# A change to a kernel

A Trainium2 kernel in Tile for eight cores. Each change is traced through the code before it is run; then its result is given, and at the end why.

## The reference

~~~python
import numpy as np
import jax
import jax.numpy as jnp
def _softmax(x, axis=-1):
    return jax.nn.softmax(x, axis=axis)
def _gelu(x):
    return jax.nn.gelu(x, approximate=True)
def _silu(x):
    return jax.nn.silu(x)
def _sigmoid(x):
    return jax.nn.sigmoid(x)
def _layernorm(x, axis=-1, eps=1e-05):
    m = jnp.mean(x, axis=axis, keepdims=True)
    v = jnp.var(x, axis=axis, keepdims=True)
    return (x - m) / jnp.sqrt(v + eps)
def _scatter_add(tgt, idx, src, axis=0):
    return tgt.at[idx].add(src)
def _segment_sum(src, seg, n):
    return jax.ops.segment_sum(src, seg, n)
kernel_name = 'mk_seq_preln_d1_jaxref_r8_c1e600'
def setup_float32(seed: int=0):
    np.random.seed(seed)
    _w = jnp.asarray
    def _L0_attn_setup():
        import jax, jax.numpy as jnp
        import numpy as np
        import math
        N_HEADS = 16
        def _rope_tables(seq_len, head_dim):
            pos = jnp.arange(seq_len, dtype=jnp.float32)
            freqs = jnp.exp(jnp.arange(0, head_dim, 2, dtype=jnp.float32) * (-math.log(10000.0) / head_dim))
            angles = pos[:, None] * freqs[None, :]
            cos_emb = jnp.zeros((seq_len, head_dim), jnp.float32).at[:, 0::2].set(jnp.cos(angles))
            sin_emb = jnp.zeros((seq_len, head_dim), jnp.float32).at[:, 1::2].set(jnp.sin(angles))
            return (cos_emb, sin_emb)
        key = jax.random.key(0)
        ks = jax.random.split(key, 5)
        B, S, D = (2, 256, 128)
        scale = 1.0 / math.sqrt(D)
        return {'x': jax.random.normal(ks[0], (B, S, D), jnp.float32), 'Wq': jax.random.normal(ks[1], (D, D), jnp.float32) * scale, 'Wk': jax.random.normal(ks[2], (D, D), jnp.float32) * scale, 'Wv': jax.random.normal(ks[3], (D, D), jnp.float32) * scale, 'Wo': jax.random.normal(ks[4], (D, D), jnp.float32) * scale}
    _L0_attn_in = _L0_attn_setup()
    def _L0_ffn_setup():
        import jax, jax.numpy as jnp
        import numpy as np
        B, S, H, F, E = (4, 256, 128, 512, 8)
        key = jax.random.key(0)
        ks = jax.random.split(key, 8)
        s = 1.0 / np.sqrt(H)
        sf = 1.0 / np.sqrt(F)
        return {'x': jax.random.normal(ks[0], (B, S, H), jnp.float32), 'wr': jax.random.uniform(ks[1], (H, E), jnp.float32, -s, s), 'br': jax.random.uniform(ks[2], (E,), jnp.float32, -s, s), 'w1': jax.random.uniform(ks[3], (E, H, F), jnp.float32, -s, s), 'b1': jax.random.uniform(ks[4], (E, F), jnp.float32, -s, s), 'w2': jax.random.uniform(ks[5], (E, F, H), jnp.float32, -sf, sf), 'b2': jax.random.uniform(ks[6], (E, H), jnp.float32, -sf, sf)}
    _L0_ffn_in = _L0_ffn_setup()
    _d = {'L0_attn_x': _L0_attn_in['x'], 'L0_attn_Wq': _L0_attn_in['Wq'], 'L0_attn_Wk': _L0_attn_in['Wk'], 'L0_attn_Wv': _L0_attn_in['Wv'], 'L0_attn_Wo': _L0_attn_in['Wo'], 'L0_ffn_wr': _L0_ffn_in['wr'], 'L0_ffn_br': _L0_ffn_in['br'], 'L0_ffn_w1': _L0_ffn_in['w1'], 'L0_ffn_b1': _L0_ffn_in['b1'], 'L0_ffn_w2': _L0_ffn_in['w2'], 'L0_ffn_b2': _L0_ffn_in['b2']}
    _x0 = _d['L0_attn_x']
    _d['L0_attn_x'] = jax.random.normal(jax.random.fold_in(jax.random.key(0), 1), (4, 1024, 128), dtype=_x0.dtype)
    del _x0
    return _d
def reference_float32(L0_attn_x, L0_attn_Wq, L0_attn_Wk, L0_attn_Wv, L0_attn_Wo, L0_ffn_wr, L0_ffn_br, L0_ffn_w1, L0_ffn_b1, L0_ffn_w2, L0_ffn_b2):
    def _L0_attn_ref(x, Wq, Wk, Wv, Wo):
        import jax, jax.numpy as jnp
        import numpy as np
        import math
        N_HEADS = 16
        def _rope_tables(seq_len, head_dim):
            pos = jnp.arange(seq_len, dtype=jnp.float32)
            freqs = jnp.exp(jnp.arange(0, head_dim, 2, dtype=jnp.float32) * (-math.log(10000.0) / head_dim))
            angles = pos[:, None] * freqs[None, :]
            cos_emb = jnp.zeros((seq_len, head_dim), jnp.float32).at[:, 0::2].set(jnp.cos(angles))
            sin_emb = jnp.zeros((seq_len, head_dim), jnp.float32).at[:, 1::2].set(jnp.sin(angles))
            return (cos_emb, sin_emb)
        B, S, D = x.shape
        H = N_HEADS
        hd = D // H
        q = (x @ Wq.T).reshape(B, S, H, hd)
        k = (x @ Wk.T).reshape(B, S, H, hd)
        v = (x @ Wv.T).reshape(B, S, H, hd)
        cos_emb, sin_emb = _rope_tables(S, hd)
        cos = cos_emb[None, :, None, :]
        sin = sin_emb[None, :, None, :]
        q = q * cos - jnp.roll(q, 1, axis=-1) * sin
        k = k * cos - jnp.roll(k, 1, axis=-1) * sin
        q = q.transpose(0, 2, 1, 3)
        k = k.transpose(0, 2, 1, 3)
        v = v.transpose(0, 2, 1, 3)
        scores = jnp.einsum('bhqd,bhkd->bhqk', q, k) / math.sqrt(hd)
        attn = jax.nn.softmax(scores, axis=-1)
        ctx = jnp.einsum('bhqk,bhkd->bhqd', attn, v)
        ctx = ctx.transpose(0, 2, 1, 3).reshape(B, S, D)
        return ctx @ Wo.T
    def _L0_ffn_ref(x, wr, br, w1, b1, w2, b2):
        import jax, jax.numpy as jnp
        import numpy as np
        B, S, H, F, E = (4, 256, 128, 512, 8)
        scores = jnp.einsum('bsh,he->bse', x, wr) + br
        expert_id = jnp.argmax(scores, axis=-1)
        h = jnp.einsum('bsh,ehf->ebsf', x, w1) + b1[:, None, None, :]
        h = jax.nn.gelu(h, approximate=False)
        y = jnp.einsum('ebsf,efh->ebsh', h, w2) + b2[:, None, None, :]
        one_hot = jax.nn.one_hot(expert_id, E, dtype=x.dtype)
        out = jnp.einsum('ebsh,bse->bsh', y, one_hot)
        return out
    x = L0_attn_x
    x = x + _L0_attn_ref(_layernorm(x, axis=-1), L0_attn_Wq, L0_attn_Wk, L0_attn_Wv, L0_attn_Wo)
    x = x + _L0_ffn_ref(_layernorm(x, axis=-1), L0_ffn_wr, L0_ffn_br, L0_ffn_w1, L0_ffn_b1, L0_ffn_w2, L0_ffn_b2)
    return x
_drawn_inputs = setup_float32
def setup_float32(seed=0):
    import zlib
    import numpy as np
    out = dict(_drawn_inputs(seed))
    spreads = {}
    factors = {'L0_ffn_b1': 3.119}
    for name, (base, spread) in spreads.items():
        noise = np.random.default_rng([zlib.crc32(name.encode()), seed]).standard_normal(out[name].shape)
        drawn = base * np.exp(spread * noise) if base else spread * noise
        out[name] = jnp.asarray(drawn.astype(out[name].dtype))
    for name, factor in factors.items():
        out[name] = (out[name] * factor).astype(out[name].dtype)
    return out
def setup_inputs():
    return {k: jnp.asarray(v).astype(jnp.bfloat16) for k, v in setup_float32(0).items()}
def reference(**inputs):
    out = reference_float32(**{k: v.astype(jnp.float32) for k, v in inputs.items()})
    return jax.tree.map(lambda v: v.astype(jnp.bfloat16), out)
~~~

## The kernel

This version passes the check below. Lines that stand in the diff are not repeated here, as marked.

~~~python
import math
import ml_dtypes
import numpy as np
import concourse.bass as bass
from concourse import mybir
DT = mybir.dt
A = mybir.AluOpType
AF = mybir.ActivationFunctionType
AX = mybir.AxisListType.X
ENG = mybir.EngineType
BF, F32, F16 = DT.bfloat16, DT.float32, DT.float16
S, D, H, HD, E, F = 1024, 128, 16, 8, 8, 512
EPS = 1e-5
NT = 4
P = "L0_attn_"
G = "L0_ffn_"
def input_shard_spec():
    return {P + "x": (("core_a", "core_b"), None, None)}
def _tables():
    pos = np.arange(S, dtype=np.float64)
    fr = np.exp(np.arange(0, HD, 2, dtype=np.float64) * (-math.log(10000.0) / HD))
    ang = pos[:, None] * fr[None, :]
    t = np.zeros((2, 128, 512), np.float64)
    for half in range(2):
        for q in range(NT):
            tok = half * 512 + np.arange(128) * NT + q
            cols = q * 128 + np.arange(128)
            for j in range(4):
                for i in range(4):
                    t[half, 32 * j + 2 * i, cols] = np.cos(ang[tok, i])
                    t[half, 32 * j + 2 * i + 1, cols] = -np.sin(ang[tok, i])
                t[half, 32 * j + 8, cols] = 1.0
    sel = np.zeros((128, 512), np.float32)
    for h in range(H):
        g, j = divmod(h, 4)
        for r in range(8):
            sel[h * 8 + 2 * (r // 2), g * 128 + 32 * j + r] = 1.0
    ident = np.eye(128, dtype=np.float32)
    cb = np.concatenate([sel, ident], 1).astype(ml_dtypes.bfloat16)
    bcol = np.zeros((128, 1), np.float32)
    for j in range(4):
        bcol[32 * j + 8] = 1.0
    iota = np.tile(np.arange(8, dtype=np.float32)[None], (128, 1))
    cf = np.concatenate([bcol, iota, ident], 1).astype(np.float32)
    return t.astype(np.float16), cb, cf
def kernel(tc, ins, outs):
    nc = tc.nc
    tab_np, cb_np, cf_np = _tables()
    tab_d = nc.inline_tensor(tab_np, name="rope_tab")
    cb_d = nc.inline_tensor(cb_np, name="const_bf")
    cf_d = nc.inline_tensor(cf_np, name="const_f32")
    x_d = ins[P + "x"]
    out = outs[0]
    V = nc.vector
    with (
        tc.sbuf_pool(name="keep", bufs=1) as kp,
        tc.sbuf_pool(name="work", bufs=2) as wp,
        tc.sbuf_pool(name="pexp", bufs=4) as ep,
        tc.psum_pool(name="psc", bufs=2) as psc,
# ... lines 60 to 77 stand in the diff
        cb = kp.tile([128, 640], BF, name="cb")
        cf = kp.tile([128, 137], F32, name="cf")
        wqk = kp.tile([128, 2, 128], BF, name="wqk")
        wvo = kp.tile([128, 2, 128], BF, name="wvo")
        w1 = kp.tile([128, E, F], BF, name="w1")
        w2 = kp.tile([128, 4, E, 128], BF, name="w2")
        wr = kp.tile([128, E], BF, name="wr")
        br = kp.tile([1, E], BF, name="br")
        b1 = kp.tile([E, F], BF, name="b1")
        b2 = kp.tile([E, 128], BF, name="b2")
        xr = x_d[0].rearrange("(h p q) d -> h p q d", h=2, q=NT)
        hs = [half, 1 - half]
        sel, ident = cb[:, 0:512], cb[:, 512:640]
        bcol, iota8, identf = cf[:, 0:1], cf[:, 1:9], cf[:, 9:137]
        with tc.manual_schedule(engines={ENG.SP}):
            for s in range(2):
                nc.sync.dma_start(out=xo[:, 4 * s : 4 * s + 4, :], in_=xr[bass.ds(hs[s], 1)].squeeze(0))
            for s in range(2):
                nc.sync.dma_start(out=tab[:, s, :], in_=tab_d[bass.ds(hs[s], 1)].squeeze(0))
            nc.sync.dma_start(out=cf[:], in_=cf_d[:, :])
            nc.sync.dma_start(out=wvo[:, 1, :], in_=ins[P + "Wo"][:, :])
            nc.sync.dma_start(out=wr[:], in_=ins[G + "wr"][:, :])
            nc.sync.dma_start(out=br[:], in_=ins[G + "br"][:].unsqueeze(0))
            nc.sync.dma_start(out=b1[:], in_=ins[G + "b1"][:, :])
            nc.sync.dma_start(out=b2[:], in_=ins[G + "b2"][:, :])
            nc.sync.dma_start(out=w1[:], in_=ins[G + "w1"][:, :, :].rearrange("e h f -> h e f"))
            w2r = ins[G + "w2"][:, :, :].rearrange("e (c f) h -> c f e h", c=4)
            for c in range(4):
                nc.sync.dma_start(out=w2[:, c], in_=w2r[c])
        epsc = kp.tile([128, 1], F32, name="epsc")
        nc.gpsimd.memset(epsc[:], EPS)
        scr = kp.tile([128, 1], F32, name="scr")
        vsp = kp.tile([128, 8, H, 9], BF, name="vsp")
        nc.gpsimd.memset(vsp[:], 1.0)
        mhalf = kp.tile([128, 4], F32, name="mhalf")
        nc.gpsimd.memset(mhalf[:], -0.5)
        ones_f = kp.tile([1, 128], F32, name="ones_f")
        nc.gpsimd.memset(ones_f[:], 1.0)
        xnT = kp.tile([128, 8, 128], BF, name="xnT")
        xnTf = xnT[:].rearrange("p q t -> p (q t)")
        ksp = kp.tile([128, 4, 1024], BF, name="ksp")
        qsp = kp.tile([128, 4, 512], BF, name="qsp")
        wts = kp.tile([128, 2, 512], BF, name="wts")
# ... lines 121 to 141 stand in the diff
            nc.scalar.dma_start(out=wqk[:, 1, :], in_=ins[P + "Wk"][:, :])
            nc.scalar.dma_start(out=wvo[:, 0, :], in_=ins[P + "Wv"][:, :])
            nc.scalar.activation(scr[:], epsc[:], AF.Sqrt)
            pw = psc.tile([128, 3, 512], F32, name="sc")
            for m in range(2):
                nc.tensor.matmul(pw[:, m, :], lhsT=wqk[:, m, :], rhs=sel, start=True, stop=True)
                nc.scalar.activation(wts[:, m, :], pw[:, m, :], AF.Copy)
            nc.tensor.matmul(pw[:, 2, 0:128], lhsT=wvo[:, 0, :], rhs=ident, start=True, stop=True)
            st = kp.tile([128, 8, 6], F32, name="st")
            m2 = kp.tile([128, 8], F32, name="m2")
            d2 = kp.tile([128, 8], F32, name="d2")
            v2 = kp.tile([128, 8], F32, name="v2")
            rs = kp.tile([128, 8], F32, name="rs")
            nb = kp.tile([128, 4], F32, name="nb")
            xn = kp.tile([128, 8, 128], BF, name="xn")
            def stats(s):
                r = slice(4 * s, 4 * s + 4)
                for q in range(4):
                    V.bn_stats(st[:, 4 * s + q, :], xo[:, 4 * s + q, :])
                V.tensor_tensor(d2[:, r], st[:, r, 1], st[:, r, 4], A.subtract)
                V.tensor_tensor(v2[:, r], st[:, r, 2], st[:, r, 5], A.add)
                V.tensor_tensor(d2[:, r], d2[:, r], d2[:, r], A.mult)
                V.scalar_tensor_tensor(v2[:, r], d2[:, r], 32.0, v2[:, r], A.mult, A.add)
                V.tensor_tensor(m2[:, r], st[:, r, 1], st[:, r, 4], A.add)
                V.tensor_scalar(m2[:, r], m2[:, r], 0.5, None, A.mult)
            def norm(q, eng):
                eng.tensor_scalar(xn[:, q, :], xo[:, q, :], m2[:, q : q + 1], rs[:, q : q + 1], A.subtract, A.mult)
            stats(0)
            sd = kp.tile([128, 4], F32, name="sd")
            nc.scalar.activation(sd[:], v2[:, 0:4], AF.Sqrt, scale=1.0 / 128, bias=epsc[:])
            nc.scalar.activation(scr[:], epsc[:], AF.Exp)
            V.reciprocal(rs[:, 0:4], sd[:])
            pt = ms([128, 4, 128], BF)
            for q in range(4):
                norm(q, V)
# ... lines 177 to 244 stand in the diff
                sc = psc.tile([128, 3, 512], F32, name="sc")
                for a in range(4):
                    for u, (b, g, m, j) in enumerate(grp):
                        kt = 4 * m + a
                        nc.tensor.matmul(
                            sc[:, u, a * 128 : a * 128 + 128],
                            lhsT=ksp[32 * j : 32 * j + 9, g, kt * 128 : kt * 128 + 128],
                            rhs=qsp[32 * j : 32 * j + 9, g, b * 128 : b * 128 + 128],
                            start=True,
                            stop=True,
                        )
                n = len(grp)
                pe = ep.tile([128, 3, 512], BF, name="pe")
                nc.scalar.activation(pe[:, :n, :], sc[:, :n, :], AF.Exp, scale=1.0 / math.sqrt(HD))
                return pe
# ... lines 260 to 269 stand in the diff
            def pv(grp, pe):
                for u, (b, g, m, j) in enumerate(grp):
# ... lines 272 to 281 stand in the diff
                            stop=m == 1 and a == 3,
                            skip_group_check=True,
                        )
                    if (g, m, j) == (3, 1, 3):
                        normctx(b, 0 if b < 3 else 12, 16)
                    if b == 3 and (g, m, j) == (2, 1, 3):
# ... lines 288 to 305 stand in the diff
                mv = wp.tile([128, 2], F32, name="mv")
                V.bn_stats(st2[:], x1[:])
                V.bn_aggr(mv[:], st2[:])
                ve = wp.tile([128, 1], F32, name="ve")
                V.tensor_scalar(ve[:], mv[:, 1:2], EPS, None, A.add)
                r2 = wp.tile([128, 1], F32, name="r2")
# ... lines 312 to 329 stand in the diff
                V.max_index(i8[:], m8[:], pr)
# ... lines 331 to 381 stand in the diff
                            pf[:, eh, :],
                            lhsT=hT[b][:, c, :],
                            rhs=w2[:, c, 4 * eh : 4 * eh + 4, :].rearrange("p e h -> p (e h)"),
                            start=c == 0,
# ... lines 386 to 391 stand in the diff
                        V.scalar_tensor_tensor(
# ... lines 393 to 440 stand in the diff
            def exchange(ev, src, c0, n):
                with tc.collective(replica_groups=[list(range(8))], shared_outs=[ev[:]], sems=1) as cc:
                    (recv,) = cc.sems
                    inc = cc.remote_dma_broadcast_einops(ev[:], src, remote_sem=recv, repeat="R p f -> S p R f")
# ... lines 445 to 450 stand in the diff
~~~

## The check

Each version is built for the chip and then run in the instruction-level simulator with its race detector on. The run must end, and the outputs must be finite and agree with the reference within bounds. A version can fail by a data race, a semaphore race, a deadlock, NaN or inf, wrong values, a read of memory that it has not written, or a refusal by the build. The simulator fills memory that was never written with NaN and refuses most reads of bytes that still belong to an earlier tile. Tile gives a tile its slot at its first write; tiles of one tag take their slots in the order in which the code first writes them, while other ready work may be reordered; a deadlock over slots is found when the kernel is built. The race detector takes semaphore waits and drains, with what follows from them, as order. Queue order serves between TensorE's matmuls and transposes, except in the row-tile case below; on another engine it does not order a compute instruction's write after an earlier compute instruction's read, whatever the distance. It also counts as data races, when nothing orders them, two engines on one PSUM bank and 32-partition quadrant, reads included; two matmuls from different row tiles of one tiling mode into one bank and quadrant; and two Pool instructions in which different Q7 cores both read or both write the same 16 partitions, the cores being counted from each operand's start partition. A wait on an engine's compute instruction covers its earlier compute instructions. Most reads of SBUF or PSUM bytes last written under another tensor's name are refused, padding included.

## Change 1, to the kernel above

~~~diff
--- before.py
+++ after.py
@@ -60,18 +60,17 @@
         tc.psum_pool(name="ppv", bufs=1) as ppv,
         tc.psum_pool(name="pms", bufs=1) as pms,
     ):
-        msb = pms.tile([128, 2, 256], F32, name="msb")
-        turn = [0]
-        def ms(shape, dt):
-            turn[0] ^= 1
-            ap = msb[: shape[0], turn[0], :]
+        msb = pms.tile([128, 512], F32, name="msb")
+        def view(ap, shape, dt):
+            ap = ap[: shape[0], :]
             if dt == BF:
                 ap = ap.bitcast(BF)
-            n = int(np.prod(shape[1:]))
-            ap = ap[:, :n]
+            ap = ap[:, : int(np.prod(shape[1:]))]
             if len(shape) == 3:
                 ap = ap.rearrange("p (a b) -> p a b", b=shape[2])
             return ap
+        def ms(shape, dt):
+            return view(msb[:], shape, dt)
         half = nc.sync.partition_id() % 2
         xo = kp.tile([128, 8, 128], BF, name="xo")
         tab = kp.tile([128, 2, 512], F16, name="tab")
@@ -121,21 +120,6 @@
         wvoT = kp.tile([128, 2, 128], BF, name="wvoT")
         wrf = kp.tile([128, E], F32, name="wrf")
         brf = kp.tile([1, E], F32, name="brf")
-        def rope(m, g, src, s, c0, n):
-            if m == 0:
-                V.tensor_tensor(qsp[:, g, c0 : c0 + n], src, tab[:, 0, c0 : c0 + n], A.mult)
-            else:
-                V.scalar_tensor_tensor(
-                    ksp[:, g, s * 512 + c0 : s * 512 + c0 + n], src, bcol, tab[:, s, c0 : c0 + n], A.add, A.mult
-                )
-        def proj(m, g, dst, s, c0, n):
-            nc.tensor.matmul(
-                dst,
-                lhsT=wts[:, m, g * 128 : g * 128 + 128],
-                rhs=xnTf[:, s * 512 + c0 : s * 512 + c0 + n],
-                start=True,
-                stop=True,
-            )
         with tc.manual_schedule(engines={ENG.PE, ENG.Activation}):
             nc.scalar.dma_start(out=wqk[:, 0, :], in_=ins[P + "Wq"][:, :])
             nc.scalar.dma_start(out=cb[:], in_=cb_d[:, :])
@@ -177,68 +161,74 @@
                 nc.tensor.transpose(pt[:, q, :], xn[:, q, :], ident)
             V.tensor_copy(xnT[:, 0:2, :], pt[:, 0:2, :])
             nc.scalar.activation(xnT[:, 2:4, :], pt[:, 2:4, :], AF.Copy)
+            def qblock(b, dst):
+                for g in range(4):
+                    nc.tensor.matmul(
+                        dst[:, g, :],
+                        lhsT=wts[:, 0, g * 128 : g * 128 + 128],
+                        rhs=xnT[:, b, :],
+                        start=True,
+                        stop=True,
+                    )
+                V.tensor_tensor(
+                    qsp[:, :, b * 128 : b * 128 + 128],
+                    dst,
+                    tab[:, 0, b * 128 : b * 128 + 128].unsqueeze(1).to_broadcast([128, 4, 128]),
+                    A.mult,
+                )
+            def kproj(g, s, dst):
+                nc.tensor.matmul(
+                    dst,
+                    lhsT=wts[:, 1, g * 128 : g * 128 + 128],
+                    rhs=xnTf[:, s * 512 : s * 512 + 512],
+                    start=True,
+                    stop=True,
+                )
+                V.scalar_tensor_tensor(
+                    ksp[:, g, s * 512 : s * 512 + 512], dst, bcol, tab[:, s, :], A.add, A.mult
+                )
+            def vproj(s):
+                pp = ms([128, 4, 128], F32)
+                for q in range(4):
+                    nc.tensor.matmul(pp[:, q, :], lhsT=xnT[:, 4 * s + q, :], rhs=wvoT[:, 0, :], start=True, stop=True)
+                V.tensor_copy(
+                    vsp[:, 4 * s : 4 * s + 4, :, 0:8], pp.rearrange("p q (h r) -> p q h r", r=8)
+                )
             pj = psc.tile([128, 3, 512], F32, name="sc")
-            proj(0, 0, pj[:, 1, 0:128], 0, 0, 128)
-            proj(1, 0, pj[:, 0, :], 0, 0, 512)
-            proj(0, 1, pj[:, 1, 128:256], 0, 0, 128)
-            proj(1, 1, pj[:, 2, :], 0, 0, 512)
-            rope(0, 0, pj[:, 1, 0:128], 0, 0, 128)
-            rope(1, 0, pj[:, 0, :], 0, 0, 512)
-            rope(0, 1, pj[:, 1, 128:256], 0, 0, 128)
-            rope(1, 1, pj[:, 2, :], 0, 0, 512)
+            qblock(0, pj[:, 1, :].rearrange("p (g t) -> p g t", g=4))
+            kproj(0, 0, pj[:, 0, :])
+            kproj(1, 0, pj[:, 2, :])
             nc.scalar.activation(wvoT[:, 0, :], pw[:, 2, 0:128], AF.Copy)
-            def pre_steps():
+            def other_ln():
                 stats(1)
                 ve = wp.tile([128, 4], F32, name="ve4")
                 V.tensor_scalar(ve[:], v2[:, 4:8], 1.0 / 128, EPS, A.mult, A.add)
                 nc.gpsimd.tensor_tensor(rs[:, 4:8], ve[:], mhalf[:], A.pow)
-                def vproj(s):
-                    for hh in range(2):
-                        pp = ms([128, 2, 128], F32)
-                        for q in range(2):
-                            k = 4 * s + 2 * hh + q
-                            nc.tensor.matmul(pp[:, q, :], lhsT=xnT[:, k, :], rhs=wvoT[:, 0, :], start=True, stop=True)
-                        V.tensor_copy(
-                            vsp[:, 4 * s + 2 * hh : 4 * s + 2 * hh + 2, :, 0:8],
-                            pp.rearrange("p q (h r) -> p q h r", r=8),
-                        )
                 vproj(0)
                 for q in range(4, 8):
                     norm(q, V)
-                yield
+            def other_t():
                 pt = ms([128, 4, 128], BF)
                 for q in range(4):
                     nc.tensor.transpose(pt[:, q, :], xn[:, 4 + q, :], ident)
                 V.tensor_copy(xnT[:, 4:8, :], pt)
-                for g in range(2):
-                    for c in range(2):
-                        pp = ms([128, 256], F32)
-                        proj(1, g, pp, 1, c * 256, 256)
-                        rope(1, g, pp, 1, c * 256, 256)
-                yield
-                vproj(1)
-                yield
-                for g in (2, 3):
-                    pp = ms([128, 128], F32)
-                    proj(0, g, pp, 0, 0, 128)
-                    rope(0, g, pp, 0, 0, 128)
-                    for s in range(2):
-                        for c in range(2):
-                            pp = ms([128, 256], F32)
-                            proj(1, g, pp, s, c * 256, 256)
-                            rope(1, g, pp, s, c * 256, 256)
-                        yield
+            def wo_t():
                 pp = ms([128, 128], F32)
                 nc.tensor.matmul(pp, lhsT=wvo[:, 1, :], rhs=ident, start=True, stop=True)
                 V.tensor_copy(wvoT[:, 1, :], pp)
                 nc.gpsimd.tensor_copy(wrf[:], wr[:])
                 nc.gpsimd.tensor_copy(brf[:], br[:])
-                for g in range(4):
-                    for c0, n in ((128, 128), (256, 256)):
-                        pp = ms([128, n], F32)
-                        proj(0, g, pp, 0, c0, n)
-                        rope(0, g, pp, 0, c0, n)
-                    yield
+            def qb(b):
+                return lambda: qblock(b, ms([128, 4, 128], F32))
+            def kp_(g, s):
+                return lambda: kproj(g, s, ms([128, 512], F32))
+            chain = [
+                ("M", 0, f)
+                for f in (
+                    other_ln, kp_(2, 0), other_t, kp_(3, 0), kp_(0, 1), kp_(1, 1), lambda: vproj(1),
+                    kp_(2, 1), kp_(3, 1), qb(1), wo_t, qb(2), qb(3),
+                )
+            ]
             pvt = {}
             ctxq = [kp.tile([128, 128], BF, name=f"ctxq{b}") for b in range(4)]
             def qk(grp):
@@ -260,10 +250,10 @@
             def normctx(b, h0, h1):
                 n = h1 - h0
                 rc = wp.tile([128, n, 1], F32, name="rc")
-                V.reciprocal(rc[:], pvt[b][:, h0:h1, 8:9])
+                V.reciprocal(rc[:], pvt[b][0][:, h0:h1, 8:9])
                 V.tensor_tensor(
                     ctxq[b][:, h0 * 8 : h1 * 8].rearrange("p (j r) -> p j r", r=8),
-                    pvt[b][:, h0:h1, 0:8],
+                    pvt[b][0][:, h0:h1, 0:8],
                     rc[:].to_broadcast([128, n, 8]),
                     A.mult,
                 )
@@ -272,10 +262,11 @@
                     h = 4 * g + j
                     first = b not in pvt
                     if first:
-                        pvt[b] = ppv.tile([128, H, 9], F32, name="pv")
+                        full = ppv.tile([128, 512], F32, name="pv")
+                        pvt[b] = full[:, 0:144].rearrange("p (h r) -> p h r", r=9), full
                     for a in range(4):
                         nc.tensor.matmul(
-                            pvt[b][:, h, :],
+                            pvt[b][0][:, h, :],
                             lhsT=pe[:, u, a * 128 : a * 128 + 128],
                             rhs=vsp[:, 4 * m + a, h, :],
                             start=first and a == 0,
@@ -288,18 +279,13 @@
                         normctx(b, 0, 12)
             x1s = [kp.tile([128, 128], F32, name=f"x1_{b}") for b in range(4)]
             ohs = [kp.tile([128, E], F32, name=f"oh_{b}") for b in range(4)]
+            ohTs = [kp.tile([E, 128], BF, name=f"ohT_{b}") for b in range(4)]
             hst = [kp.tile([128, 4, 128], F32, name=f"hst_{b}") for b in range(3)]
             hT = [kp.tile([128, 4, 128], BF, name=f"hT_{b}") for b in range(4)]
             ob = kp.tile([128, 4, 128], BF, name="ob")
-            def ffn1(b):
-                last = b == 3
-                pt = ms([128, 128], BF)
-                nc.tensor.transpose(pt, ctxq[b][:], ident)
-                cT = wp.tile([128, 128], BF, name="cT")
-                V.tensor_copy(cT[:], pt)
-                yield 1
-                py = ms([128, 128], F32)
-                nc.tensor.matmul(py, lhsT=cT[:], rhs=wvoT[:, 1, :], start=True, stop=True)
+            mk_d = [nc.dram_tensor(f"mask_d{b}", [E * 128], BF) for b in range(3)]
+            env = {}
+            def ln_pre(b, py):
                 x1 = x1s[b]
                 V.tensor_tensor(x1[:], py, xo[:, b, :], A.add)
                 st2 = wp.tile([128, 6], F32, name="st2")
@@ -312,18 +298,30 @@
                 nc.gpsimd.tensor_tensor(r2[:], ve[:], mhalf[:, 0:1], A.pow)
                 xn2 = wp.tile([128, 128], F32, name="xn2")
                 V.tensor_scalar(xn2[:], x1[:], mv[:, 0:1], r2[:], A.subtract, A.mult)
-                yield 2
-                yield 2
-                px = ms([128, 128], F32)
-                nc.tensor.transpose(px, xn2[:], identf)
+                env["xn2", b] = xn2
+            def ctx_t(b, pt):
+                nc.tensor.matmul(pt, lhsT=ctxq[b][:], rhs=ident, start=True, stop=True)
+                cT = wp.tile([128, 128], BF, name="cT")
+                V.tensor_copy(cT[:], pt)
+                env["cT", b] = cT
+            def wo(b, py, st):
+                nc.tensor.matmul(
+                    py, lhsT=env["cT", b][:], rhs=wvoT[:, 1, :], start=st, stop=True, skip_group_check=True
+                )
+                ln_pre(b, py)
+            def x_t(b, px, st):
+                nc.tensor.matmul(
+                    px, lhsT=env["xn2", b][:], rhs=identf, start=st, stop=True, skip_group_check=True
+                )
                 xTf = wp.tile([128, 128], F32, name="xTf")
                 V.tensor_copy(xTf[:], px)
                 xTb = wp.tile([128, 128], BF, name="xTb")
                 nc.gpsimd.tensor_copy(xTb[:], xTf[:])
-                yield 1
-                pr = ms([128, E], F32)
-                nc.tensor.matmul(pr, lhsT=xTf[:], rhs=wrf[:], start=True, stop=False)
-                nc.tensor.matmul(pr, lhsT=ones_f[:], rhs=brf[:], start=False, stop=True)
+                env["xT", b] = xTf, xTb
+            def router(b, pr, st):
+                xTf, _ = env["xT", b]
+                nc.tensor.matmul(pr, lhsT=xTf[:], rhs=wrf[:], start=st, stop=False, skip_group_check=True)
+                nc.tensor.matmul(pr, lhsT=ones_f[:], rhs=brf[:], start=False, stop=True, skip_group_check=True)
                 m8 = wp.tile([128, 8], F32, name="m8")
                 i8 = wp.tile([128, 8], DT.uint32, name="i8")
                 V.max(m8[:], pr)
@@ -331,51 +329,107 @@
                 oh = wp.tile([128, E], BF, name="oh")
                 V.tensor_scalar(oh[:], iota8, i8[:, 0:1], None, A.is_equal)
                 nc.gpsimd.tensor_copy(ohs[b][:], oh[:])
-                yield 1
+                env["oh", b] = oh
+            def oh_t(b, po):
+                nc.tensor.matmul(po, lhsT=env["oh", b][:], rhs=ident, start=True, stop=True)
+                V.tensor_copy(ohTs[b][:], po)
+            def mask_dma(b):
+                mk = wp.tile([128, E * 128], BF, name="mk")
+                nc.sync.dma_start(out=mk_d[b][:].rearrange("(e t) -> e t", e=E), in_=ohTs[b][:])
+                nc.sync.dma_start(out=mk[:], in_=mk_d[b][:].unsqueeze(0).to_broadcast([128, E * 128]))
+                env["mk", b] = mk
+            def f1_steps(b, ph):
+                xm = env["xm", b]
+                steps = []
+                def part(fc, lo, hi):
+                    def go():
+                        for e in range(lo, hi):
+                            if e < E:
+                                nc.tensor.matmul(
+                                    ph[:, fc, :],
+                                    lhsT=w1[:, e, fc * 128 : fc * 128 + 128],
+                                    rhs=xm[:, e, :],
+                                    start=e == 0,
+                                    stop=False,
+                                )
+                            else:
+                                nc.tensor.matmul(
+                                    ph[:, fc, :],
+                                    lhsT=b1[:, fc * 128 : fc * 128 + 128],
+                                    rhs=ohTs[b][:],
+                                    start=False,
+                                    stop=True,
+                                )
+                        if hi == 9:
+                            if b < 3:
+                                V.tensor_copy(hst[b][:, fc, :], ph[:, fc, :])
+                            elif fc % 2 == 1:
+                                nc.scalar.activation(hT[b][:, fc - 1 : fc + 1, :], ph[:, fc - 1 : fc + 1, :], AF.Gelu)
+                    return go
+                for fc in range(4):
+                    steps += [(False, part(fc, 0, 5)), (True, part(fc, 5, 9))]
+                return steps
+            f1 = []
+            free = [True]
+            def xm_step(b):
                 xm = wp.tile([128, E, 128], BF, name="xm")
-                for c in range(2):
-                    pm = ms([128, 4, 128], BF)
-                    for e in range(4):
-                        nc.tensor.transpose(
-                            pm[:, e, :], oh[:, 4 * c + e : 4 * c + e + 1].to_broadcast([128, 128]), ident
-                        )
-                    V.tensor_tensor(
-                        xm[:, 4 * c : 4 * c + 4, :], pm, xTb[:].unsqueeze(1).to_broadcast([128, 4, 128]), A.mult
-                    )
-                    yield 1
-                po = ms([E, 128], BF)
-                nc.tensor.transpose(po, oh[:], ident)
-                ohT = wp.tile([E, 128], BF, name="ohT")
-                V.tensor_copy(ohT[:], po)
-                yield 1
-                pb = ms([128, 128], F32)
-                nc.tensor.matmul(pb, lhsT=ohT[:], rhs=b2[:], start=True, stop=True)
-                V.tensor_tensor(x1[:], pb, x1[:], A.add)
-                for c2 in range(2):
-                    ph = ms([128, 2, 128], F32)
-                    for c in range(2):
-                        fc = 2 * c2 + c
-                        for e in range(E):
-                            nc.tensor.matmul(
-                                ph[:, c, :],
-                                lhsT=w1[:, e, fc * 128 : fc * 128 + 128],
-                                rhs=xm[:, e, :],
-                                start=e == 0,
-                                stop=False,
-                            )
-                            if e in (2, 5):
-                                yield 0
-                        nc.tensor.matmul(
-                            ph[:, c, :], lhsT=b1[:, fc * 128 : fc * 128 + 128], rhs=ohT[:], start=False, stop=True
-                        )
-                        yield 0
-                    if last:
-                        nc.scalar.activation(hT[b][:, 2 * c2 : 2 * c2 + 2, :], ph, AF.Gelu)
-                    else:
-                        V.tensor_copy(hst[b][:, 2 * c2 : 2 * c2 + 2, :], ph)
-            def ffn2(b):
-                pf = psc.tile([128, 3, 512], F32, name="sc")
+                V.tensor_tensor(
+                    xm[:],
+                    env["mk", b][:].rearrange("p (e t) -> p e t", e=E),
+                    env["xT", b][1][:].unsqueeze(1).to_broadcast([128, E, 128]),
+                    A.mult,
+                )
+                env["xm", b] = xm
+                f1.extend(f1_steps(b, ms([128, 4, 128], F32)))
+            def ffn_chain(b):
+                nxt = pvt
+                return [
+                    ("M", 0, lambda: ctx_t(b, ms([128, 128], F32))),
+                    ("P", 1, lambda: wo(b, nxt[b + 1][1][:, 144:272], False)),
+                    ("P", 3, lambda: x_t(b, nxt[b + 1][1][:, 272:400], False)),
+                    ("P", 1, lambda: router(b, nxt[b + 1][1][:, 400:408], False)),
+                    ("M", 1, lambda: (oh_t(b, ms([E, 128], F32)), mask_dma(b))),
+                    ("N", 4, lambda: xm_step(b)),
+                ]
+            units = []
+            for b in range(4):
+                order = [(g, m) for m in range(2) for g in range(4)] if b == 0 else [
+                    (g, m) for g in range(4) for m in range(2)
+                ]
+                units += [(b, g, m, j) for g, m in order for j in range(4)]
+            groups = [units[i : i + 3] for i in range(0, len(units), 3)]
+            tick = [0]
+            def fill():
+                tick[0] += 1
+                did = False
+                if chain:
+                    kind, delay, fn = chain[0]
+                    if tick[0] >= env.get("last", 0) + delay and (kind != "M" or free[0]):
+                        chain.pop(0)
+                        fn()
+                        env["last"] = tick[0]
+                        did = kind == "M"
+                if not did and f1:
+                    free[0], fn = f1.pop(0)
+                    fn()
+            pes = [qk(groups[0])]
+            fill()
+            pes.append(qk(groups[1]))
+            fill()
+            for i, grp in enumerate(groups):
+                if i + 2 < len(groups):
+                    pes.append(qk(groups[i + 2]))
+                pv(grp, pes[i])
+                for b in range(3):
+                    if (b, 3, 1, 3) in grp:
+                        chain += ffn_chain(b)
+                fill()
+            for b in range(2):
+                nc.scalar.activation(hT[b][:], hst[b][:], AF.Gelu)
+            pf = [psc.tile([128, 3, 512], F32, name="sc") for _ in range(2)]
+            def ffn2(b, pf):
                 acc = x1s[b][:]
+                pb = pf[:, 2, 0:128]
                 for eh in range(2):
                     for c in range(4):
                         nc.tensor.matmul(
@@ -386,6 +440,9 @@
                             stop=c == 3,
                         )
                         yield
+                    if eh == 0 and b < 3:
+                        nc.tensor.matmul(pb, lhsT=ohTs[b][:], rhs=b2[:], start=True, stop=True)
+                        V.tensor_tensor(x1s[b][:], pb, x1s[b][:], A.add)
                     for e4 in range(4):
                         e = 4 * eh + e4
                         nxt = ob[:, b, :] if e == E - 1 else wp.tile([128, 128], F32, name="acc")[:]
@@ -393,48 +450,46 @@
                             nxt, pf[:, eh, e4 * 128 : e4 * 128 + 128], ohs[b][:, e : e + 1], acc, A.mult, A.add
                         )
                         acc = nxt
-            units = []
-            for b in range(4):
-                order = [(0, 0), (1, 0), (0, 1), (1, 1), (2, 0), (2, 1), (3, 0), (3, 1)] if b == 0 else [
-                    (g, m) for g in range(4) for m in range(2)
-                ]
-                units += [(b, g, m, j) for g, m in order for j in range(4)]
-            groups = [units[i : i + 3] for i in range(0, len(units), 3)]
-            pend = [pre_steps()]
-            def fill():
-                while pend:
-                    try:
-                        next(pend[0])
-                        return
-                    except StopIteration:
-                        pend.pop(0)
-            started = set()
-            pes = [qk(groups[0])]
-            fill()
-            pes.append(qk(groups[1]))
-            fill()
-            for i, grp in enumerate(groups):
-                if i >= 1 and i + 1 < len(groups):
-                    pes.append(qk(groups[i + 1]))
-                pv(grp, pes[i])
-                for b in range(3):
-                    if b in pvt and b not in started and (b, 3, 1, 3) in grp:
-                        started.add(b)
-                        pend.append(ffn1(b))
+            print("left", len(f1), len(chain))
+            while f1 or chain:
                 fill()
-            while pend:
-                fill()
-            for b in range(3):
-                nc.scalar.activation(hT[b][:], hst[b][:], AF.Gelu)
+            nc.scalar.activation(hT[2][:], hst[2][:], AF.Gelu)
             def f2all():
                 for b in range(3):
-                    yield from ffn2(b)
+                    yield from ffn2(b, pf[b % 2])
             f2 = f2all()
-            for k in ffn1(3):
-                for _ in range(2 * k):
+            def more(n):
+                for _ in range(n):
                     next(f2, None)
-            for _ in f2:
-                pass
+            acc3 = pvt[3][1]
+            ctx_t(3, ms([128, 128], F32))
+            wo(3, acc3[:, 144:272], False)
+            more(3)
+            x_t(3, acc3[:, 272:400], False)
+            more(1)
+            router(3, acc3[:, 400:408], False)
+            more(2)
+            pm = ms([128, 8, 128], BF)
+            oh3 = env["oh", 3]
+            xm3 = wp.tile([128, E, 128], BF, name="xm")
+            env["xm", 3] = xm3
+            for e in range(E):
+                nc.tensor.transpose(pm[:, e, :], oh3[:, e : e + 1].to_broadcast([128, 128]), ident)
+            for c in range(2):
+                V.tensor_tensor(
+                    xm3[:, 4 * c : 4 * c + 4, :],
+                    pm[:, 4 * c : 4 * c + 4, :],
+                    env["xT", 3][1][:].unsqueeze(1).to_broadcast([128, 4, 128]),
+                    A.mult,
+                )
+            oh_t(3, pf[1][0:E, 2, 256:384])
+            pb = pf[1][:, 2, 384:512]
+            more(2)
+            nc.tensor.matmul(pb, lhsT=ohTs[3][:], rhs=b2[:], start=True, stop=True)
+            V.tensor_tensor(x1s[3][:], pb, x1s[3][:], A.add)
+            for _, fn in f1_steps(3, ms([128, 4, 128], F32)):
+                fn()
+            more(100)
             evA = kp.tile([128, 8, 384], BF, name="evA")
             evB = kp.tile([128, 8, 128], BF, name="evB")
             dst = out[:, :, :].flatten().rearrange("(r p q) -> p r q", r=8, p=128)
@@ -445,6 +500,6 @@
                     cc.wait_inc(recv, inc if isinstance(inc, int) else 16, acquire=[ev[:]])
                 nc.sync.dma_start(out=dst[:, :, c0 : c0 + n], in_=ev[:])
             exchange(evA, ob[:, 0:3, :].rearrange("p t d -> p (t d)"), 0, 384)
-            for _ in ffn2(3):
+            for _ in ffn2(3, pf[1]):
                 pass
             exchange(evB, ob[:, 3, :], 384, 128)
~~~

### Trace

Step 1, hunks in order.
- `msb` becomes one `[128, 512]` F32 tile, one bank; `ms` always returns it from column 0.
- `rope` and `proj` are removed; `qblock` and `kproj` replace them (qsp, ksp), and `vproj` (vsp) moves out of `pre_steps`.
- `pre_steps` becomes a `chain` of 13 closures, kind "M".
- `normctx` and `pv`: the `ppv` tile grows to 512 columns. Columns 0:144 hold the context; the rest is scratch.
- `ffn1` splits into `ctx_t`, `ln_pre`, `wo`, `x_t`, `router`, `oh_t`, `mask_dma`, `f1_steps`, `xm_step`; DRAM tensors `mk_d`, tag `mk`, tiles `ohTs` are new.
- `fill` has a tick counter and a `free` flag; `qk` runs two groups ahead.
- Two `pf` tiles of tag `sc`; `ffn2` gets the `b2` term; batch 3 has its own tail.

Step 2, space and shapes. PSUM is 2 x 3 banks (`sc`) + 1 (`ppv`) + 1 (`pms`) = 8 banks, if the unseen `ppv` and `pms` lines add no other tag. `pm = ms([128, 8, 128], BF)` is 1024 x 2 = 2048 bytes, one bank exactly. `mk` adds 2 x 2 KiB per partition, which is small. `kproj` writes 512 F32 columns, one bank. These fit.

Step 3, do projections precede their readers? The tick is i + 3 at the fill of loop trip i. Tick 1 is `other_ln` (with `vproj(0)`), tick 2 `kp_(2, 0)`. Trip 0 issues `qk(groups[2])`, units 6 to 8, which needs g = 2, m = 0: written at tick 2. Trip 2 issues groups[4], g = 3, m = 0: written at tick 4. Trip 3 issues groups[5], whose last units are (0,1): `kp_(0, 1)` ran at tick 5. `pv` of group 5 needs `vsp` 4 to 7: `vproj(1)` ran at tick 7, trip 4. Trip 8 issues groups[10], with the first b = 1 unit: `qb(1)` ran at tick 10, trip 7. No reader comes before its writer.

Step 4, can a closure overwrite `msb` while an FFN1 group is open? `f1.pop(0)` sets `free[0]` False after `part(fc, 0, 5)` and True after `part(fc, 5, 9)`, which also copies `ph[:, fc, :]` to `hst`. An "M" entry needs `free[0]`. So an "M" write lands only between finished chunks, and for b < 3 each chunk is already copied out. This is held by `(kind != "M" or free[0])`.

Step 5, timing of the chains. Unit 31 is in group 10, so `ffn_chain(0)` is appended at trip 10. Tick 13 still runs `qb(3)`; `ctx_t(0)` is tick 14, `wo(0)` 15, `x_t(0)` 18, `router(0)` 19, `oh_t(0)` 20, `xm_step(0)` 24 (trip 21). They write `pvt[1]`, first written in group 10 and replaced in group 21 by unit 64. The router at trip 16 is inside that life.
For b = 1: `ctx_t` 26, `wo` 27, `x_t` 30, `router` 31, `oh_t` 33, `xm_step` 37, in `pvt[2]`, which lives until unit 96 in group 32 (trip 32). Tick 31 is trip 28, inside.
For b = 2: `ctx_t` 39, `wo` 40, `x_t` 43, `router` 44, all in `pvt[3]`. There are 43 groups, so the last fill is tick 45, where b = 1's eighth f1 step also ends. Thus `hst[1]` is complete before its Gelu, and `oh_t(2)` and `xm_step(2)` run in the `while f1 or chain` loop.

Step 6, does the scratch start clean? `wo(b, nxt[b + 1][1][:, 144:272], False)` passes `start=False`. The Trainium skill's PSUM page says a `first_mm` matmul clears the written bits of the whole 2 KiB bank over the quadrants written, and that a later matmul without it overwrites where the bit is clear and adds where it is set. For b = 0 the tile `pvt[1]` had its first `pv` matmul with `start=first and a == 0`, 128 output partitions, all four quadrants. Bits of columns 144 to 407 are then clear, so `wo(0)` overwrites. `x_t` takes 272:400 and `router` 400:408, each once. The same holds for b = 1 in `pvt[2]` and b = 2 in `pvt[3]`. The first use in each tile is right.

Step 7, is any scratch range used twice in one tile? `nxt[b + 1]` for b = 2 is `pvt[3]`. The tail sets `acc3 = pvt[3][1]` and calls `wo(3, acc3[:, 144:272], False)`, `x_t(3, acc3[:, 272:400], False)`, `router(3, acc3[:, 400:408], False)`. These are the same tile and the same columns that b = 2 wrote at ticks 40, 43 and 44. What could clear the bits between? The `pv` matmuls of b = 3 set start only for unit 96, in group 32, since `first = b not in pvt`; `wo(2)` came at trip 37, later. `ln_pre`, `xTf` and `V.max` only read, and VectorE does not change bits in any case. No new `ppv` tile is taken. So on `wo(3)` the bits of 144:272 are set.
The result is `py` = ctx(2) Wo + ctx(3) Wo. Then `V.tensor_tensor(x1[:], py, xo[:, b, :], A.add)` puts batch 2's attention term into batch 3's residual. `x_t(3)` adds xn2(2) transposed to xn2(3), and `router(3)` adds batch 2's scores. Batch 3's residual, chosen expert and FFN input are all wrong, yet finite, and `ob[:, 3, :]` goes out by `exchange(evB, ...)`. The order is fixed, since PE is in `manual_schedule`.

Step 8, the mask's DRAM round trip. `mask_dma` stores `ohTs[b]` to `mk_d[b]` and loads it back on the same queue. The DMA page says queue order does not order such a pair; it takes a wait on the first DMA's semaphore. Whether Tile derives that wait for a tensor from `nc.dram_tensor`, rather than a pool, the printed lines do not show. This remains a possible race only. The content is right: `mk[p, e*128+t]` is the one-hot of token t.

Step 9, the `pf` tiles. `pf[0]` is first written by `more(3)`, `pf[1]` by `oh_t(3, pf[1][0:E, 2, 256:384])` later, so tag order agrees. Uses of bank 2 in `pf[1]` are single-shot `start=True` matmuls on disjoint columns. `more` runs 3 + 1 + 2 + 2 = 8 yields, then `more(100)` finishes 24, so `ob[:, 0:3]` is complete before `evA`.

Step 10, slots of `work`, two deep. `xTb(2)` at tick 43 takes the slot of `xTb(0)`, last read at tick 24; `xm3` takes that of `xm(1)`, whose readers end at tick 45. No cycle appears.

Step 11, weighing. The accumulation of batch 3 onto batch 2's leftover in `pvt[3]` is certain on every schedule and raises no error by itself. The DRAM pair is possible only, resting on unseen tracking. The forecast is a completed run with finite but wrong values in the fourth token block.

Verdict before the run: it gives wrong values (chance of passing: 4 in 100).

### Result

The version gave wrong values.

~~~text
AssertionError: relative error 1.636145e-01 > 2e-2
assert 0.16361451226887744 < 0.02
~~~

## Trying a fix

Step 7 found the fault: relative error 0.1636 against 2e-2 fits token block 3 accumulated onto batch 2's leftovers in `pvt[3]`. A repair can clear the written bits before batch 3's scratch products; `wo(3, ...)` is the first of them, and one start there serves all three column ranges.

~~~diff
--- before.py
+++ after.py
@@ -464,5 +464,5 @@
             acc3 = pvt[3][1]
             ctx_t(3, ms([128, 128], F32))
-            wo(3, acc3[:, 144:272], False)
+            wo(3, acc3[:, 144:272], True)
             more(3)
             x_t(3, acc3[:, 272:400], False)
~~~

The start clears the bits of the whole bank in all four quadrants, so `wo(3)` overwrites, and `x_t(3)` and `router(3)` overwrite clear columns; the router's bias product still adds. No `pv` matmul follows, and clearing keeps the context data. No space is added. The remaining risk is a second fault hidden by this one; values and traced lifetimes otherwise look sound. Chance of passing: 85 in 100.

The patched version passed the check.

The run confirms that batch 3's values come right with the bits cleared at `wo(3)`, and that the `mk_d` pair raises no report; the patched version was not run on a chip. The patch cures the fault and gives up nothing: scratch, schedule and the two later False flags stay. Another place to mend is the scratch itself: `ms(...)` views with `True` for the tail's three products.

## Why change 1 failed

The deciding rule is on the Trainium skill's PSUM page: a matmul without `first_mm` adds where the written bit is set and overwrites where it is clear, and `first_mm` clears the bits of the bank but not its data. Before the change `ffn1` took each product's tile from `ms(...)` and began each sum with `start=True` or a transpose, so an earlier batch's leftovers could not enter. By the same PSUM rule a chip would add too and be harmed (not run).

The trace in hindsight. Step 7 decided it, by asking whether a scratch range is used twice within one tile. Two details elsewhere are wrong. Step 2 calls the `ppv` and `pms` lines unseen, though the diff prints both pools with `bufs=1`. Step 5 counts `ctx_t`, `oh_t` and `xm_step` among the writers of the `pvt` tiles, though `ffn_chain` gives the first two `ms(...)`, which is `msb`, and `xm_step` writes `xm` in SBUF and takes an `ms(...)` view for the FFN1 sums; of the chain only `wo`, `x_t` and `router` write the `pvt` tiles. Step 8's doubt about `mk_d` is settled for the checker, since the patched version keeps that store and load and passed. Both versions ran, so space was not the trouble.

To carry over. When matmuls with start False borrow columns of a bank that another group's start cleared, list every use of each column range in that tile's life: only the first use after the clear overwrites, and a second one adds to the old result.
